# A change to a kernel

A Trainium2 kernel in raw Bass. Each change is traced through the code before it is run; then its result is given, and at the end why.

## The inputs

From the reference program:

~~~python
kernel_name = 'mk_gps_d1_gnn_r8_3be802'
~~~

The reference program's inputs, by name, type and shape:

~~~text
x: float32 [1250, 1024]
src: int32 [41250]
dst: int32 [41250]
L0_gnn_rms_w: float32 [1024]
L0_gnn_W_down: float32 [1024, 256]
L0_gnn_Wl: float32 [256, 256]
L0_gnn_Wr: float32 [256, 256]
L0_gnn_att: float32 [4, 64]
L0_gnn_W_up: float32 [256, 1024]
L0_mix_W_q: float32 [1024, 1024]
L0_mix_W_k: float32 [1024, 1024]
L0_mix_W_v: float32 [1024, 1024]
L0_ffn_gate_w: float32 [2, 1024]
L0_ffn_w1: float32 [2, 1024, 512]
L0_ffn_b1: float32 [2, 512]
L0_ffn_w2: float32 [2, 512, 1024]
L0_ffn_b2: float32 [2, 1024]
L0_ffn_sw1: float32 [1024, 512]
L0_ffn_sb1: float32 [512]
L0_ffn_sw2: float32 [512, 1024]
L0_ffn_sb2: float32 [1024]
~~~

## The kernel

This version passes the check below. Parts that the changes do not touch are left out, as marked.

~~~python
import numpy as np
import concourse.bass as bass
from concourse import mybir
from contextlib import ExitStack
f32, i32, bf16 = mybir.dt.float32, mybir.dt.int32, mybir.dt.bfloat16
ALU = mybir.AluOpType
ACT = mybir.ActivationFunctionType
AXX = mybir.AxisListType.X
N, D, HID, H, E = 1250, 1024, 256, 4, 41250
DH = HID // H
PR, T = 125, 10
NB, BR = 5, 250
KD = D // 128
G = 10
BLOCKS = E // G
EP = E // PR
QC = -(-(BLOCKS + N) // 128)
SLOTS = QC + T - 1
ROW = 125
ROWS = E // ROW
XLW, XRW = HID + H, HID + 2 * H
SUMW = HID + 2 * H + 1
RING = 4
PER_BUF = -(-G * XLW // SUMW)
BIG = 1.0e30
RNE = 12582912.0
NEG_SLOPE = 0.2
assert NB % 2 == 1 and KD // 2 == NB - 1
assert E == BLOCKS * G == PR * EP == ROWS * ROW and EP % G == 0 and QC == NB * KD + 2
class Steps:
    def __init__(self, eng, sem):
        self.eng, self.sem, self.done, self.turn = eng, sem, 0, 0
    def add(self, ins):
        ins.then_inc(self.sem, 1)
        self.done += 1
    def wait(self):
        self.eng.wait_ge(self.sem, self.turn + self.done)
    def link(self, ins):
        self.add(ins)
        self.wait()
    def enter(self, i, per):
        self.start, self.per, self.done = self.done, per, 0
        self.turn = i * per + self.start
    def leave(self, times):
        assert self.done == self.per, (self.done, self.per)
        self.done, self.turn = self.start + times * self.per, 0
def gps_layer(nc, x, src, dst, rms_w, W_down, Wl, Wr, att, W_up, W_q, W_k, W_v,
              gate_w, w1, b1, w2, b2, sw1, sb1, sw2, sb2, out):
    dram = lambda name, shape, dt=f32: nc.dram_tensor(name, shape, dt, kind="Internal").ap()
# ... lines 50 to 58 left out
    with ExitStack() as ctx:
        sb = lambda name, shape, dt=f32: ctx.enter_context(nc.sbuf_tensor(name, shape, dt))
        sem = lambda name: ctx.enter_context(nc.semaphore(name))
        WT = sb("WT", [128, 3 * KD * D])
        arena = sb("arena", [128, RING * G * XLW + G * HID])
        blk = sb("blk", [128, 6500])
        wraw = sb("wraw", [128, 2, D])
# ... lines 66 to 68 left out
        def third(a, n):
            return WT[:, 2 * KD * D + a:2 * KD * D + a + n]
# ... lines 71 to 75 left out
        shiftA, shiftB, before = (third(7632 + PR * i, PR)[0:PR] for i in range(3))
# ... lines 77 to 85 left out
        XL = arena[:, 0:RING * G * XLW].rearrange("p (r j w) -> p r j w", r=RING, j=G)
        msg = arena[:, RING * G * XLW:].rearrange("p (j f) -> p j f", j=G)
        XB = blk[:, 0:2000].rearrange("p (k r) -> p k r", k=KD)
        KVb = blk[:, 2000:4000].rearrange("p (k r) -> p k r", k=KD)
        QN = blk[:, 4000:6000 + BR]
        Qb = QN[:, 0:2000].rearrange("p (k r) -> p k r", k=KD)
        RH = arena[:, 0:QC * SUMW].rearrange("p (q w) -> p q w", q=QC)
        acc = blk[0:PR, 0:T * SUMW].rearrange("p (t w) -> p t w", t=T)
        RH_END = QC * SUMW
        def lane(a, *shape):
            n = int(np.prod(shape))
            v = arena[:, RH_END + a:RH_END + a + n]
            return v.rearrange("p (j w) -> p j w", w=shape[1]) if len(shape) == 2 else v
        ML = lane(0, QC, H)
        NL = lane(168, QC)
        PF = lane(210, QC + 1)
        FW = lane(254, QC, H)
        BW = lane(422, QC, H)
        FL = lane(590, QC, 9)
        FG = lane(968, QC, 9)
# ... lines 106 to 119 left out
        diff = sb("diff", [128, 128])
        ident = sb("ident", [128, 128])
        ones = sb("ones", [128, 128])
        onesb = sb("onesb", [PR, 128], bf16)
# ... lines 124 to 145 left out
        TAB = sb("TAB", [128, QC, 2 * G], i32)
        idx = sb("idx", [128, RING, G], i32)
        XR = sb("XR", [128, RING, XRW])
        bcol = sb("bcol", [128, 6], i32)
        tab_rows = sb("tab_rows", [128, 6, 2 * G], i32)
        ncol = sb("ncol", [128, RING], i32)
        pen = sb("pen", [128, RING, G])
        sc = sb("sc", [128, RING, G, H])
        mx = sb("mx", [128, H])
        oo = sb("oo", [128, 2, HID])
        MR = sb("MR", [128, QC, H])
        DN = sb("DN", [128, QC, H])
# ... lines 158 to 160 left out
        gwd = sb("gwd", [128, KD])
        b1s = sb("b1s", [128, 12])
        b2s = sb("b2s", [128, 3, KD])
        vb = sb("vb", [128, 2, BR])
        sq = sb("sq", [128, 2, 2 * BR])
        laneT = sq[:, :, :].rearrange("p a b -> p (a b)")[0:H, 0:774].rearrange("p (a l) -> p a l", a=6)
        part = sq[:, :, :].rearrange("p a b -> p (a b)").rearrange("p (k r) -> p k r", k=4)
        msk = vb[:, :, :]
        hot = vb[:, :, :].rearrange("p a b -> p (a b)")[:, 0:3 * PR].rearrange("p (k n) -> p k n", k=3)
        nrm = sb("nrm", [128, ROWS])
        gacc = sb("gacc", [128, KD])
        gpart = sb("gpart", [128, KD])
        flat = lambda t: t.rearrange("p a b -> p (a b)")
        src_sb = flat(oo[0:PR, :, :])[:, 0:EP].bitcast(i32)
        dst_sb = flat(vb[0:PR, :, :])[:, 0:EP].bitcast(i32)
        heads = nrm[:, 0:ROWS]
        heads_i = flat(sq[0:1, :, :])[:, 0:ROWS].bitcast(i32)
        slot_c = flat(sq[0:1, :, :])[:, ROWS:ROWS + SLOTS * (T - 1)].rearrange("p (s t) -> p s t", t=T - 1)
        hitA, hitB = (flat(XR[0:PR, :, :])[:, 420 * i:420 * i + 420].bitcast(bf16).rearrange("p (t q) -> p t q", t=T)
                      for i in range(2))
        yrow = [blk[0:PR, 5000:5000 + D].rearrange("p (k d) -> p k d", k=2),
                XR[0:PR, :, :].rearrange("p a b -> p (a b)")[:, 0:D].rearrange("p (k d) -> p k d", k=2)]
        ps = [ctx.enter_context(nc.psum_tensor(f"ps{i}", [128, 512], f32)) for i in range(8)]
        consts = sem("consts"); dv = sem("dv"); pl = sem("pl"); passed = sem("passed")
        ld_small = sem("ld_small"); ld_edges = sem("ld_edges"); ld_x = sem("ld_x"); ld_wd = sem("ld_wd")
        tab_ready = sem("tab_ready"); tab_stored = sem("tab_stored")
        heads_f = sem("heads_f"); heads_bc = sem("heads_bc"); rows_wanted = sem("rows_wanted")
        rows_here = sem("rows_here"); first_edges = sem("first_edges"); next_edges = sem("next_edges")
        unaligned = sem("unaligned"); unaligned_sums = sem("unaligned_sums"); hits = sem("hits")
        group_counts = sem("group_counts"); index_ready = sem("index_ready")
        wd_ready = sem("wd_ready"); var_ready = sem("var_ready"); std_ready = sem("std_ready")
        xn_ready = sem("xn_ready"); xT_pe = sem("xT_pe"); xT_act = sem("xT_act"); xT_dve = sem("xT_dve")
        xT_stored = sem("xT_stored"); hT_pe = sem("hT_pe"); hT_act = sem("hT_act"); lr_pe = sem("lr_pe")
        lr_act = sem("lr_act"); tabs_ready = sem("tabs_ready"); tabs_stored = sem("tabs_stored")
        w_ld = [sem("w_ld0"), sem("w_ld1")]
        wv_ld = [sem("wv_ld0"), sem("wv_ld1")]; half_pe = sem("half_pe"); half_act = sem("half_act")
        w_pe = sem("w_pe"); w_act = sem("w_act")
        tab_here = [sem(f"tab_here{k}") for k in range(6)]; edges_ready = sem("edges_ready")
        xl_here = [sem(f"xl_here{r}") for r in range(RING)]
        scores = sem("scores"); exps = sem("exps"); mul_act = sem("mul_act"); part_sums = sem("part_sums"); sums = sem("sums"); o_ready = sem("o_ready")
        o_stored = [sem("o_stored0"), sem("o_stored1")]
        xb_here = sem("xb_here"); kvq_pe = sem("kvq_pe"); sq_act = sem("sq_act")
        kv_dve = sem("kv_dve"); sq_pe = sem("sq_pe"); norm_act = sem("norm_act")
        block_dve = sem("block_dve"); q_stored = sem("q_stored")
        stats_stored = sem("stats_stored"); nodes_stored = sem("nodes_stored"); lanes_here = sem("lanes_here")
        ends_ready = sem("ends_ready"); ends_T = sem("ends_T"); carry_ready = sem("carry_ready")
        carry_back = sem("carry_back"); shift_ready = sem("shift_ready"); factor_act = sem("factor_act")
        factors_ready = sem("factors_ready"); factors_stored = sem("factors_stored")
        factors_here = sem("factors_here"); o_here = sem("o_here"); xl2_here = sem("xl2_here")
        hot_ready = sem("hot_ready"); apart = sem("apart"); rh_ready = sem("rh_ready"); slot_pe = sem("slot_pe"); acc_zero = sem("acc_zero"); slot_dve = sem("slot_dve")
        self_ready = sem("self_ready"); self_act = sem("self_act"); gnn_ready = sem("gnn_ready")
        gT_pe = sem("gT_pe"); gT_dve = sem("gT_dve")
        ff_w = sem("ff_w"); ff_small = sem("ff_small")
        xrow_here = sem("xrow_here"); q_here = sem("q_here"); slices_dve = sem("slices_dve"); x1_pe = sem("x1_pe"); x1_dve = sem("x1_dve"); mean_pe = sem("mean_pe")
        cen_dve = sem("cen_dve"); sqr_act = sem("sqr_act"); var_pe = sem("var_pe"); dev_act = sem("dev_act")
        x2_dve = sem("x2_dve"); gate_pe = sem("gate_pe"); mask_dve = sem("mask_dve"); h_pe = sem("h_pe")
        h_dve = sem("h_dve"); h_act = sem("h_act"); y_pe = sem("y_pe"); y_dve = sem("y_dve")
        yT_pe = sem("yT_pe"); yr_act = sem("yr_act"); yr_dve = sem("yr_dve"); out_stored = [sem("out_stored0"), sem("out_stored1")]
        block = ctx.enter_context(nc.Block())
        def alone(eng, s, value):
            eng.wait_ge(s, value)
            eng.sem_inc(passed)
        def chunk_of(slot, tile):
            return nc.s_assert_within(slot - tile, 0, QC - 1, skip_runtime_bounds_check_because=
                                      "tile t takes the slots from (its first chunk) + t up to (the next tile's) + t")
        @block.sync
        def _(sp):
            for s in (q_stored, *o_stored, *out_stored):
                sp.sem_inc(s)
            sp.dma_start(heads_i, dst[::ROW].rearrange("(a r) -> a r", a=1), allow_slow_non_contiguous=True).then_inc(ld_edges, 16)
            sp.dma_start(src_sb, src.rearrange("(p e) -> p e", p=PR)).then_inc(ld_edges, 16)
            sp.dma_start(dst_sb, dst.rearrange("(p e) -> p e", p=PR)).then_inc(ld_edges, 16)
            def load_w(r, W, to, done):
                sp.dma_start(to, W[bass.ds(r * 128, 128), :]).then_inc(done, 16)
            def load_rows_of_x(b):
                if b:
                    sp.wait_ge(ld_x, 16 * b)
                sp.dma_start(x_all[:, bass.ds(2 * b, 2), :], x[bass.ds(b * BR, BR), :].rearrange("(t p) d -> p t d", p=PR)).then_inc(ld_x, 16)
            for k in range(2):
# ... lines 240 to 264 left out
            def row_block(b, more_x=False, more_w=False):
                sp.wait_ge(xT_act, 2 * b + 2)
                sp.wait_ge(xT_dve, 2 * b + 2)
                sp.dma_start(xnT_d[bass.ds(b, 1)].rearrange("a p f -> (a p) f"),
                             xnTb.rearrange("p k r -> p (k r)")).then_inc(xT_stored, 16)
                if more_x:
                    load_rows_of_x(b + 3)
                if more_w:
                    for k in range(2):
                        alone(sp, half_pe, 4 * b + 2 * k + 2)
                        load_w(2 * b + 2 + k, W_q, raw[:, k, :], w_ld[k])
            def store_tables(b):
                alone(sp, tabs_ready, b + 1)
                rows = bass.ds(b * BR, BR)
                sp.dma_start(xl_tab[rows, :].rearrange("(t p) w -> p t w", p=PR), XLs[:, bass.ds(2 * b, 2), :]).then_inc(tabs_stored, 16)
                sp.dma_start(xr_tab[rows, :].rearrange("(t p) w -> p t w", p=PR), XRs[:, bass.ds(2 * b, 2), :]).then_inc(tabs_stored, 16)
# ... lines 281 to 299 left out
            def load_x(b):
                sp.dma_start(XB.rearrange("p k r -> p (k r)"),
                             xnT_d[bass.ds(b, 1)].rearrange("a p f -> (a p) f")).then_inc(xb_here, 16)
            def store_maxima(q):
                alone(sp, scores, q + 1)
                sp.dma_start(m_d[bass.ds(q * 128, 128), :],
                             MR[:, bass.ds(q, 1), :].rearrange("p a h -> p (a h)")).then_inc(stats_stored, 16)
            def store_sums(q, e):
                alone(sp, o_ready, 2 + q + 1)
                sp.dma_start(o_d[bass.ds(q, 1)].rearrange("a p f -> (a p) f"), oo[:, e % 2, :]).then_inc(o_stored[e % 2], 16)
            def edge_block(b, more):
                for e in range(KD):
                    store_sums(KD * b + e, e)
                    store_maxima(KD * b + e + 2)
                    if e == KD - 2 and more:
                        alone(sp, kvq_pe, 1 + KD * b + KD)
                        load_x(b + 1)
                alone(sp, norm_act, 1 + b + 1)
                sp.dma_start(q_d[bass.ds(b, 1)].rearrange("a p f -> (a p) f"), QN).then_inc(q_stored, 16)
            load_x(0)
            store_maxima(0)
            store_maxima(1)
            with sp.Fori(0, NB - 1) as b:
                edge_block(b, True)
            edge_block(NB - 1, False)
            sp.wait_ge(stats_stored, 16 * QC)
            sp.wait_ge(nodes_stored, 16)
            sp.dma_start(ML, m_d.rearrange("(l j) h -> l j h", j=QC)).then_inc(lanes_here, 16)
            sp.dma_start(NL, n_d.rearrange("(l j) a -> l (j a)", j=QC)).then_inc(lanes_here, 16)
            def load_sums(a, z):
                sp.dma_start(RH[:, a:z, 0:HID], o_d[a:z].rearrange("q p f -> p q f")).then_inc(o_here, 16)
            sp.wait_ge(o_stored[0], 1 + 16 * (QC // 2 - 1))
            sp.wait_ge(o_stored[1], 1 + 16 * (QC // 2 - 1))
            load_sums(2 * PER_BUF, QC - 2)
            store_sums(QC - 2, 0)
            load_sums(0, PER_BUF - 1)
            store_sums(QC - 1, 1)
            sp.wait_ge(o_stored[0], 1 + 16 * (QC // 2))
            sp.wait_ge(o_stored[1], 1 + 16 * (QC // 2))
            load_sums(PER_BUF - 1, 2 * PER_BUF)
            load_sums(QC - 2, QC)
            sp.wait_ge(q_stored, 1 + 16 * NB)
            sp.dma_start(XL2, xl_tab.rearrange("(t p) w -> p t w", p=PR)).then_inc(xl2_here, 16)
            sp.wait_ge(factors_ready, 1)
            sp.dma_start(f_d.rearrange("(l j) w -> l j w", j=QC), FL).then_inc(factors_stored, 16)
            sp.wait_ge(factors_stored, 16)
            sp.dma_start(FG, f_d.rearrange("(q p) w -> p q w", p=128)).then_inc(factors_here, 16)
            sp.dma_start(wraw[:, :, :], W_up.rearrange("(k p) d -> p k d", p=128)).then_inc(ff_w, 16)
            sp.wait_ge(kvq_pe, 1 + NB * KD)
            for e, w in enumerate((w1[0], w1[1], sw1)):
                sp.dma_start(w1s[:, e], w.rearrange("(k p) h -> p k h", p=128)).then_inc(ff_w, 16)
            for e, w in enumerate((w2[0], w2[1], sw2)):
                sp.dma_start(w2s[:, e], w.rearrange("(k p) d -> p k d", p=128)).then_inc(ff_w, 16)
            def load_rows(b):
                sp.dma_start(xrow, x[bass.ds(b * BR, BR), :].rearrange("(k p) d -> p k d", p=PR)).then_inc(xrow_here, 16)
            def load_q(b):
                sp.dma_start(qn, q_d[bass.ds(b, 1)].rearrange("a p f -> (a p) f")).then_inc(q_here, 16)
            def store_rows(b):
                for h in range(2):
                    alone(sp, yr_act, 1 + 2 * b + h + 1)
                    alone(sp, yr_dve, 1 + 2 * b + h + 1)
                    sp.dma_start(out[bass.ds(b * BR, BR), h * 512:h * 512 + 512].rearrange("(k p) d -> p k d", p=PR),
                                 yrow[h]).then_inc(out_stored[h], 16)
            sp.wait_ge(slot_dve, 3 + SLOTS)
            load_rows(0)
            load_q(0)
            def load_next(b):
                alone(sp, x1_pe, KD * b + KD)
                load_rows(b + 1)
                alone(sp, slices_dve, 3 * b + 2)
                load_q(b + 1)
            load_next(0)
            with sp.Fori(0, NB - 2) as b:
                load_next(b + 1)
                store_rows(b)
            store_rows(NB - 2)
            store_rows(NB - 1)
            for h in range(2):
                sp.wait_ge(out_stored[h], 1 + 16 * NB)
        @block.gpsimd
        def _(pool):
            g = nc.gpsimd
# ... lines 382 to 393 left out
            with pool.Fori(0, QC // 6) as i:
                at.enter(i, 2 * 6)
                for k in range(6):
                    at.add(g.tensor_copy(bcol[:, k:k + 1], bidx[:, bass.ds(6 * i + k, 1)]))
# ... lines 398 to 408 left out
            def gather(q, e):
                r = e % RING
                alone(pool, sums, q + 1)
                at.add(g.tensor_copy(idx[:, r, :], TAB[:, bass.ds(q, 1), 0:G].rearrange("p a w -> p (a w)")))
                at.add(g.tensor_copy(ncol[:, r:r + 1], nidx[:, bass.ds(q, 1)]))
                alone(pool, pl, at.turn + at.done)
                g.indirect_dma_start(XR[:, r, :], None, xr_tab[:, :],
                                     bass.IndirectOffsetOnAxis(ncol[:, r:r + 1], 0)).then_inc(xl_here[r], 16)
                for j in range(G):
                    g.indirect_dma_start(XL[:, r, j, :], None, xl_tab[:, :],
                                         bass.IndirectOffsetOnAxis(idx[:, r, j:j + 1], 0)).then_inc(xl_here[r], 16)
            with pool.Fori(0, NB) as b:
                at.enter(b, 2 * KD)
                for e in range(KD):
                    gather(KD * b + e, e)
            at.leave(NB)
            gather(NB * KD, 0)
            gather(NB * KD + 1, 1)
            pool.wait_ge(block_dve, 1 + NB)
            pool.wait_ge(q_stored, 1 + 16 * NB)
            g.memset(acc, 0.0).then_inc(acc_zero, 1)
            g.iota(iota_n, pattern=[[1, N]], base=0, channel_multiplier=0, allow_small_or_imprecise_dtypes=True).then_inc(consts, 1)
        @block.scalar
        def _(act):
            for s in (half_act, lr_act, hT_act, w_act, sq_act, norm_act, yr_act, o_ready, o_ready):
                act.sem_inc(s)
            a = nc.scalar
            def transposed_rows(w, i, done):
                for k in range(2):
                    alone(act, w_pe, done + 2 * i + k + 1)
                    for h in range(2):
                        last = a.copy(wt[:, w, 4 * h:4 * h + 4, bass.ds((2 * i + k) * 128, 128)],
                                      ps[2 * k + h][:, :].rearrange("p (k r) -> p k r", k=4))
                    last.then_inc(w_act, 1)
            def half_row(b, c):
                k, h = c // 2, c % 2
                alone(act, half_pe, 4 * b + c + 1)
                a.copy(wt[:, 1, 4 * h:4 * h + 4, bass.ds((2 * b + k) * 128, 128)],
                       ps[7][:, :].rearrange("p (k r) -> p k r", k=4)).then_inc(half_act, 1)
            def deviation(b):
                act.wait_ge(var_ready, b + 1)
                a.activation(vr[:, 1], vr[:, 0], ACT.Sqrt).then_inc(std_ready, 1)
            def copy_rows(b, first=False):
                if not first:
                    alone(act, xT_stored, 16 * b)
                    alone(act, hT_pe, b)
                for k in range(2):
                    act.wait_ge(xT_pe, 4 * b + 2 * k + 1)
                    a.copy(xnTb[:, 0:4, PR * k:PR * k + PR],
                           ps[2 * k][:, 0:4 * PR].rearrange("p (k r) -> p k r", k=4)).then_inc(xT_act, 1)
            def copy_hidden(b):
                alone(act, lr_pe, 1 + 2 * b)
                act.wait_ge(hT_pe, b + 1)
                a.copy(hTb, ps[4][:, 0:2 * BR].rearrange("p (k r) -> p k r", k=2)).then_inc(hT_act, 1)
            def scale_rows(b):
                for k in range(2):
                    alone(act, lr_pe, 1 + 2 * b + k + 1)
                    for to, cut in ((XLs, slice(0, HID)), (XRs, slice(HID, 2 * HID))):
                        last = a.mul(to[:, bass.ds(2 * b + k, 1), 0:HID].rearrange("p a d -> p (a d)"),
                                     ps[5 + k][0:PR, cut], rms[:, bass.ds(b, 1), k])
                    last.then_inc(lr_act, 1)
# ... lines 470 to 477 left out
            def row_block(b, ahead):
                half_row(b, 0)
                copy_hidden(b)
                half_row(b, 1)
                copy_rows(b + 1)
                half_row(b, 2)
                scale_rows(b)
                half_row(b, 3)
                if ahead:
                    deviation(b + 2)
# ... lines 488 to 496 left out
            def weigh(q, e):
                r = e % RING
                act.wait_ge(scores, q + 1)
                a.activation(sc[:, r], sc[:, r], ACT.Exp).then_inc(exps, 1)
                act.wait_ge(exps, q + 1)
                for j in range(G):
                    for h in range(H):
                        m = XL[:, r, j, h * DH:h * DH + DH]
                        last = a.mul(m, m, sc[:, r, j, h:h + 1])
                last.then_inc(mul_act, 1)
            def take_sum(q, e, stored):
                alone(act, o_stored[e % 2], 1 + 16 * stored)
                act.wait_ge(sums, RING + q + 1)
                a.copy(oo[:, e % 2, :], ps[5 + e % 2][:, 0:HID]).then_inc(o_ready, 1)
            weigh(0, 0)
            weigh(1, 1)
            with act.Fori(0, NB) as b:
                for e in range(KD):
                    u, k = KD * b + e, e % 2
                    take_sum(u, e, 4 * b + e // 2)
                    if e == 0:
                        alone(act, block_dve, 1 + b)
                        alone(act, q_stored, 1 + 16 * b)
                    if e >= 2:
# ... lines 521 to 548 left out
            def squares(b, odd):
                act.wait_ge(cen_dve, b + 1)
                a.activation(sqT, x2T[odd], ACT.Square).then_inc(sqr_act, 1)
            def deviations(b, first=False):
                if not first:
                    alone(act, x2_dve, b)
                act.wait_ge(var_pe, b + 1)
                a.activation(nrm[:, 0:BR], ps[2][:, 0:BR], ACT.Sqrt, bias=eps[:, :]).then_inc(dev_act, 1)
# ... lines 557 to 578 left out
        def _(dve):
            for s in (block_dve, kv_dve, slot_dve, slot_dve, slot_dve, y_dve, yr_dve):
                dve.sem_inc(s)
            v = nc.vector
            at = Steps(dve, dv)
            TT, TS, STT, RED = v.tensor_tensor, v.tensor_scalar, v.scalar_tensor_tensor, v.tensor_reduce
# ... lines 585 to 588 left out
            dve.wait_ge(consts, 5)
            TS(ident[:, :], diff[:, :], 0.0, None, ALU.is_equal)
            TS(shiftA, diff[0:PR, 0:PR], -1.0, None, ALU.is_equal)
            TS(shiftB, diff[0:PR, 0:PR], float(PR - 1), None, ALU.is_equal)
# ... lines 593 to 598 left out
            at.link(TT(cmp1, ps[7][0:PR, None, 0:ROWS].to_broadcast([PR, T, ROWS]),
                       nid[:, :, None].to_broadcast([PR, T, ROWS]), ALU.is_lt))
            at.link(RED(ix[:, 0, 0:T], cmp1, AXX, ALU.add))
            at.link(TS(ix[:, 1, 0:T], ix[:, 0, 0:T], -1.0, 0.0, ALU.add, ALU.max))
            v.tensor_copy(ridx[:, :], ix[:, 1, 0:T]).then_inc(rows_wanted, 1)
# ... lines 604 to 627 left out
            def copy_rows(b):
                for k in range(2):
                    dve.wait_ge(xT_pe, 4 * b + 2 * k + 2)
                    v.tensor_copy(xnTb[:, 4:8, PR * k:PR * k + PR],
                                  ps[2 * k + 1][:, 0:4 * PR].rearrange("p (k r) -> p k r", k=4)).then_inc(xT_dve, 1)
            heads_view = lambda ap: ap.rearrange("p t (h d) -> p t h d", h=H)
            all_t = lambda ap: ap[:, None, :].to_broadcast([PR, 2, HID])
            def tables(b):
                xl, xr = (t[:, bass.ds(2 * b, 2), :] for t in (XLs, XRs))
                alone(dve, lr_act, 1 + 2 * b + 2)
                at.link(TT(tmpX, xl[:, :, 0:HID], all_t(att2[0:PR]), ALU.mult))
                at.link(RED(lin[:, 0], heads_view(tmpX), AXX, ALU.add))
                at.link(TT(tmpX, xr[:, :, 0:HID], all_t(att2[0:PR]), ALU.mult))
                at.link(RED(lin[:, 1], heads_view(tmpX), AXX, ALU.add))
                at.link(TT(tmpX, xr[:, :, 0:HID], xl[:, :, 0:HID], ALU.add))
                at.link(STT(tmpX, tmpX, 0.0, all_t(att8[0:PR]), ALU.max, ALU.mult))
                at.link(RED(lin[:, 2], heads_view(tmpX), AXX, ALU.add))
                at.link(TT(lin[:, 3], lin[:, 0], lin[:, 1], ALU.add))
                at.add(TT(lin[:, 4], lin[:, 2], lin[:, 3], ALU.add))
# ... lines 647 to 658 left out
            v.memset(ix[:, 2, T:], float(E))
            at.link(RED(ix[:, 0, 0:T], cmp1[:, :, 0:ROW], AXX, ALU.add))
            STT(ix[:, 2, 0:T], ix[:, 1, 0:T], float(ROW), ix[:, 0, 0:T], ALU.mult, ALU.add).then_inc(first_edges, 1)
            dve.wait_ge(first_edges, 1)
            first = ix[:, 2, 0:T]
            def floor_div(to, a, d, margin, w):
                at.link(TS(ix[:, w, 0:T], a, 1.0 / d, -margin, ALU.mult, ALU.add))
                at.link(TS(to, ix[:, w, 0:T], RNE, -RNE, ALU.add, ALU.add))
# ... lines 667 to 691 left out
            at.link(TT(slot_c, cols[0:1, 0:SLOTS, None].to_broadcast([1, SLOTS, T - 1]),
                       thr[:, None, :].to_broadcast([1, SLOTS, T - 1]), ALU.is_ge))
            at.link(RED(slot_t[:, :], slot_c, AXX, ALU.add))
            v.tensor_copy(slot_i[:, :], slot_t[:, :])
            dve.wait_ge(group_counts, 1)
            at.link(TT(uns[:, 0], gid[:, :], ps[4][:, QC:2 * QC], ALU.subtract))
            at.link(TS(uns[:, 1], uns[:, 0], BLOCKS - 0.5, None, ALU.is_lt))
            TS(bidx[:, 0:QC], uns[:, 0], float(BLOCKS - 1), None, ALU.min)
            at.link(TT(ngf[:, :], uns[:, 1], ps[4][:, 0:QC], ALU.mult))
            at.link(TS(ngf[:, :], ngf[:, :], -1.0, None, ALU.add))
            TS(nidx[:, :], ngf[:, :], 0.0, None, ALU.max).then_inc(index_ready, 1)
            copy_rows(0)
            dve.wait_ge(tab_stored, 16)
            normalise_rows(1)
            def next_rows(b):
                alone(dve, xT_stored, 16 * b + 16)
                alone(dve, hT_pe, b + 1)
                copy_rows(b + 1)
            with dve.Fori(0, NB - 2) as b:
                at.enter(b, 20)
                next_rows(b)
                normalise_rows(b + 2)
                tables(b)
            at.leave(NB - 2)
            next_rows(NB - 2)
            tables(NB - 2)
            tables(NB - 1)
            def score(q, e, uses):
                r = e % RING
                s = sc[:, r]
                dve.wait_ge(xl_here[r], 16 * (G + 1) * uses)
                at.add(TT(pen[:, r, :], TAB[:, bass.ds(q, 1), G:2 * G].rearrange("p a w -> p (a w)"), ngf[:, bass.ds(q, 1)].to_broadcast([128, G]), ALU.not_equal))
                at.link(TT(msg, XL[:, r, :, 0:HID], XR[:, r, None, 0:HID].to_broadcast([128, G, HID]), ALU.add))
                at.link(STT(msg, msg, 0.0, att8[:, None, :].to_broadcast([128, G, HID]), ALU.max, ALU.mult))
                at.link(RED(s, msg.rearrange("p j (h d) -> p j h d", h=H), AXX, ALU.add))
                at.link(TT(s, s, XL[:, r, :, HID:], ALU.add))
                at.link(TT(s, s, XR[:, r, None, HID:HID + H].to_broadcast([128, G, H]), ALU.add))
                at.link(STT(s, pen[:, r, :, None].to_broadcast([128, G, H]), -BIG, s, ALU.mult, ALU.add))
                at.link(RED(mx[:, :], s.rearrange("p j h -> p h j"), AXX, ALU.max))
                at.link(TT(MR[:, bass.ds(q, 1), :].rearrange("p a h -> p (a h)"), mx[:, :], XR[:, r, HID + H:], ALU.max))
                TT(s, s, MR[:, bass.ds(q, 1), :].to_broadcast([128, G, H]), ALU.subtract).then_inc(scores, 1)
            def message(q, e):
                r = e % RING
                x = XL[:, r, :, 0:HID]
                dve.wait_ge(exps, q + 1)
                at.add(RED(DN[:, bass.ds(q, 1), :].rearrange("p a h -> p (a h)"), sc[:, r].rearrange("p j h -> p h j"),
                            AXX, ALU.add))
                dve.wait_ge(mul_act, q + 1)
                at.link(TT(x[:, 0:5], x[:, 0:5], x[:, 5:10], ALU.add))
                TT(x[:, 0:2], x[:, 0:2], x[:, 2:4], ALU.add).then_inc(part_sums, 1)
            dve.wait_ge(edges_ready, 1)
            score(0, 0, 1)
            score(1, 1, 1)
            message(0, 0)
            with dve.Fori(0, NB) as b:
                at.enter(b, KD * 11 + 3)
                for e in range(KD):
                    u = KD * b + e
                    score(u + 2, e + 2, 2 * b + (e + 2) // RING + 1)
                    message(u + 1, e + 1)
                    if e == 0:
                        alone(dve, block_dve, 1 + b)
                    dve.wait_ge(sq_act, 1 + u + 1)
                    TT(KVb[:, e, :], ps[e % 2][:, 0:BR], vb[:, e % 2, :], ALU.mult).then_inc(kv_dve, 1)
                dve.wait_ge(norm_act, 1 + b + 1)
                at.link(TS(nrm[:, 0:BR], nrm[:, 0:BR], 1e-12, None, ALU.max))
                at.link(v.reciprocal(nrm[:, 0:BR], nrm[:, 0:BR]))
                for e in range(KD):
                    last = STT(KVb[:, e, :], KVb[:, e, :], 1.0, nrm[:, 0:BR], ALU.mult, ALU.mult, accum_out=gpart[:, e:e + 1])
                at.link(last)
                TT(gacc[:, :], gacc[:, :], gpart[:, :], ALU.add).then_inc(block_dve, 1)
            at.leave(NB)
            message(NB * KD + 1, 1)
            at.link(TS(gacc[:, :], gacc[:, :], 1.0 / N, None, ALU.mult))
            dve.wait_ge(lanes_here, 32)
            v.memset(PF[:, 0:1], -BIG)
            v.memset(PF[:, QC:], -BIG)
            v.tensor_copy(ends[:, 2, :], NL[:, 0:1].to_broadcast([128, H]))
            v.tensor_copy(ends[:, 3, :], NL[:, QC - 1:QC].to_broadcast([128, H]))
            TT(edge_pen[:, 0], NL, NL[:, 0:1].to_broadcast([128, QC]), ALU.is_equal)
            TT(edge_pen[:, 1], NL, NL[:, QC - 1:QC].to_broadcast([128, QC]), ALU.is_equal)
            at.link(TT(PF[:, 1:QC], NL[:, 1:QC], NL[:, 0:QC - 1], ALU.is_equal))
            TS(edge_pen, edge_pen, BIG, -BIG, ALU.mult, ALU.add)
            at.link(TS(PF[:, 1:QC], PF[:, 1:QC], BIG, -BIG, ALU.mult, ALU.add))
            for h in range(H):
                v.tensor_tensor_scan(FW[:, :, h], PF[:, 0:QC], ML[:, :, h], -BIG, ALU.add, ALU.max)
                last = v.tensor_tensor_scan(BW[:, ::-1, h], PF[:, 1:QC + 1][:, ::-1], ML[:, ::-1, h], -BIG, ALU.add, ALU.max)
            at.link(last)
            v.tensor_copy(ends[:, 0, :], FW[:, QC - 1, :])
            v.tensor_copy(ends[:, 1, :], BW[:, 0, :]).then_inc(ends_ready, 1)
            dve.wait_ge(ends_T, 1)
            eT = ps[3][0:H, :].rearrange("p (a l) -> p a l", a=4)
            joined, single, sf, sb_ = laneT[:, 0, :], laneT[:, 1, 0:128], laneT[:, 2, :], laneT[:, 3, :]
            lastN = laneT[:, 4, 0:128]
            v.memset(joined, -BIG)
            v.memset(sf[:, 0:1], -BIG)
            v.memset(sb_[:, 128:129], -BIG)
            at.link(v.tensor_copy(lastN, eT[:, 3]))
            TT(single, lastN, eT[:, 2], ALU.is_equal)
            at.link(TT(joined[:, 1:128], lastN[:, 0:127], eT[:, 2, 1:128], ALU.is_equal))
            TS(single, single, BIG, -BIG, ALU.mult, ALU.add)
            at.link(TS(joined[:, 1:128], joined[:, 1:128], BIG, -BIG, ALU.mult, ALU.add))
            TT(laneT[:, 5, 0:128], single, joined[:, 1:129], ALU.add)
            at.link(TT(lastN, single, joined[:, 0:128], ALU.add))
            v.tensor_tensor_scan(sf[:, 1:129], lastN, eT[:, 0], -BIG, ALU.add, ALU.max)
            at.link(v.tensor_tensor_scan(sb_[:, 0:128][:, ::-1], laneT[:, 5, 0:128][:, ::-1], eT[:, 1, ::-1], -BIG, ALU.add, ALU.max))
            TT(lastN, sf[:, 0:128], joined[:, 0:128], ALU.add)
            TT(laneT[:, 5, 0:128], sb_[:, 1:129], joined[:, 1:129], ALU.add).then_inc(carry_ready, 1)
            dve.wait_ge(carry_back, 1)
            at.link(v.tensor_copy(carry.rearrange("p a h -> p (a h)"), ps[4][:, 0:3 * H]))
            wide = lambda ap: ap.to_broadcast([128, QC, H])
            at.link(TT(FW, FW, BW, ALU.max))
            for d in range(2):
                at.link(TT(BW, wide(edge_pen[:, d, :, None]), wide(carry[:, None, d, :]), ALU.add))
                at.link(TT(FW, FW, BW, ALU.max))
            TT(FL[:, :, 0:H], ML, FW, ALU.subtract).then_inc(shift_ready, 1)
            at.link(v.tensor_copy(PF[:, 0:1], carry[:, 2, 0:1]))
            at.link(TS(FL[:, :, 2 * H:], PF[:, 0:QC, None], -0.5, None, ALU.is_lt))
            TT(FL[:, :, H:2 * H], FW, wide(FL[:, :, 2 * H:]), ALU.mult)
            dve.wait_ge(factor_act, 1)
            v.memset(edge_pen[:, 0, 0:1], 0.0).then_inc(factors_ready, 1)
            dve.wait_ge(factors_here, 16)
            dve.wait_ge(o_here, 16 * 4)
            r4 = RH[:, :, 0:HID].rearrange("p q (h d) -> p q h d", h=H)
            TT(RH[:, :, HID:HID + H], DN[:, :, :], FG[:, :, 0:H], ALU.mult)
            v.tensor_copy(RH[:, :, HID + H:], FG[:, :, H:])
            def scale_sums(q, n):
                w = bass.ds(q, n)
                TT(r4[:, w], r4[:, w], FG[:, w, 0:H, None].to_broadcast([128, n, H, DH]), ALU.mult).then_inc(rh_ready, 1)
            def add_slots(i, ahead):
                if ahead:
                    scale_sums(3 * i + 6, 3)
                for k in range(3):
                    s = 3 * i + k
                    t0 = dve.value_load(slot_i[0:1, bass.ds(s, 1)], min_val=0, max_val=T - 1)
                    at_t = acc[:, bass.ds(t0, 1), :].rearrange("p a w -> p (a w)")
                    alone(dve, slot_dve, 3 + s)
                    dve.wait_ge(slot_pe, 3 + s + 1)
                    TT(at_t, at_t, ps[k][0:PR, 0:SUMW], ALU.add).then_inc(slot_dve, 1)
            scale_sums(0, 6)
            dve.wait_ge(acc_zero, 1)
            with dve.Fori(0, QC // 3 - 2) as i:
                add_slots(i, True)
            with dve.Fori(QC // 3 - 2, SLOTS // 3) as i:
                add_slots(i, False)
            dve.wait_ge(slot_dve, 3 + SLOTS)
            has = acc[:, :, SUMW - 1:SUMW]
            wide = lambda ap: ap.to_broadcast([PR, T, H])
            at.link(TS(es[:, 1, :, 0:1], has, -1.0, 1.0, ALU.mult, ALU.add))
            at.link(TT(es[:, 0], esel[:, :, :], wide(es[:, 1, :, 0:1]), ALU.mult))
            at.link(TT(es[:, 1], es[:, 0], acc[:, :, HID + H:HID + 2 * H], ALU.add))
            TT(es[:, 0], esel[:, :, :], es[:, 1], ALU.subtract).then_inc(self_ready, 1)
            dve.wait_ge(self_act, 1)
            dve.wait_ge(xl2_here, 16)
            x4 = XL2[:, :, 0:HID].rearrange("p t (h d) -> p t h d", h=H)
            a4 = acc[:, :, 0:HID].rearrange("p t (h d) -> p t h d", h=H)
            per_head = lambda ap: ap[:, :, :, None].to_broadcast([PR, T, H, DH])
            TT(es[:, 1], es[:, 0], acc[:, :, HID:HID + H], ALU.add)
            at.link(TT(x4, x4, per_head(es[:, 0]), ALU.mult))
            at.link(TS(es[:, 1], es[:, 1], 1e-16, None, ALU.add))
            at.link(v.reciprocal(es[:, 0], es[:, 1]))
# ... lines 853 to 863 left out
            def normalise_q(b, half):
                if half == 0:
                    alone(dve, q_here, 16 * (b + 1))
                    at.link(TS(q_norm, q_norm, 1e-12, None, ALU.max))
                    at.link(v.reciprocal(q_norm, q_norm))
                q = qT[:, 4 * half:4 * half + 4]
                at.link(TT(q, q, q_norm[:, None, :].to_broadcast([128, 4, BR]), ALU.mult))
            def residual(b, odd, e):
                dve.wait_ge(x1_pe, KD * b + e + 1)
                STT(x1T[odd][:, e], qT[:, e], gacc[:, e:e + 1], ps[3 + e % 2][:, 0:BR], ALU.mult, ALU.add).then_inc(x1_dve, 1)
            def add_slices(s):
                at.link(TT(part, s[:, 0:4], s[:, 4:8], ALU.add))
                at.link(TT(part[:, 0:2], part[:, 0:2], part[:, 2:4], ALU.add))
                TT(part[:, 0], part[:, 0], part[:, 1], ALU.add).then_inc(slices_dve, 1)
            def centre(b, odd):
                dve.wait_ge(x1_dve, KD * b + KD)
                add_slices(x1T[odd])
                dve.wait_ge(mean_pe, b + 1)
                TT(x2T[odd], x1T[odd], ps[5][:, None, 0:BR].to_broadcast([128, KD, BR]), ALU.subtract).then_inc(cen_dve, 1)
            def sum_squares(b):
                dve.wait_ge(sqr_act, b + 1)
                add_slices(sqT)
            def normalise(b, odd):
                dve.wait_ge(dev_act, b + 1)
                at.link(v.reciprocal(nrm[:, 0:BR], nrm[:, 0:BR]))
                TT(x2T[odd], x2T[odd], nrm[:, None, 0:BR].to_broadcast([128, KD, BR]), ALU.mult).then_inc(x2_dve, 1)
            def gate_sums(b, odd):
                dve.wait_ge(x2_dve, b + 1)
                at.link(TS(part[:, 0], x2T[odd][:, 0], gwd[:, 0:1], None, ALU.mult))
                for k in range(1, KD):
                    ins = STT(part[:, 0], x2T[odd][:, k], gwd[:, k:k + 1], part[:, 0], ALU.mult, ALU.add)
                    if k < KD - 1:
                        at.link(ins)
                ins.then_inc(slices_dve, 1)
            def masks(b, hidden):
                if hidden is not None:
                    alone(dve, h_dve, hidden)
                dve.wait_ge(gate_pe, b + 1)
                TS(msk[:, 0, :], ps[5][:, 0:BR], 0.0, None, ALU.is_le)
                TS(msk[:, 1, :], ps[5][:, 0:BR], 0.0, None, ALU.is_gt).then_inc(mask_dve, 1)
# ... lines 904 to 937 left out
            with dve.Fori(0, NB // 2) as i:
                at.enter(i, 2 * 16)
                for odd in range(2):
                    feed_forward(2 * i + odd, odd, True)
# ... lines 942 to 944 left out
        def _(pe):
            for s in (kvq_pe, lr_pe, slot_pe, slot_pe, slot_pe, *([sums] * RING)):
                pe.sem_inc(s)
            mm = nc.tensor.matmul
            def chain(out_ap, pairs, start=True, stop=True):
                for n, (l, r) in enumerate(pairs):
                    last = mm(out_ap, l, r, start=start and n == 0, stop=stop and n == len(pairs) - 1)
                return last
# ... lines 953 to 955 left out
            def transpose_row(k, src):
                for c in range(KD):
                    last = nc.tensor.transpose(ps[2 * k + c // 4][:, (c % 4) * 128:(c % 4) * 128 + 128],
                                               src[:, k, c * 128:c * 128 + 128], ident[:, :])
                last.then_inc(w_pe, 1)
            def transpose_half(b, c):
                k, h = c // 2, c % 2
                if h == 0:
                    alone(pe, w_ld[k], 16 * (KD // 2 + b + 1))
                alone(pe, half_act, 1 + 4 * b + c)
                for n in range(4):
                    last = nc.tensor.transpose(ps[7][:, n * 128:n * 128 + 128],
                                               raw[:, k, (4 * h + n) * 128:(4 * h + n) * 128 + 128], ident[:, :])
                last.then_inc(half_pe, 1)
            def transpose_rows(b, first=False):
                for k in range(2):
                    for h in range(2):
                        if h == 0:
                            pe.wait_ge(xn_ready, 2 * b + k + 1)
                            if not first:
                                alone(pe, xT_act, 2 * b)
                                alone(pe, xT_dve, 2 * b)
                        for c in range(4):
                            last = nc.tensor.transpose(ps[2 * k + h][:, c * PR:c * PR + PR],
                                                       wraw[0:PR, k, (4 * h + c) * 128:(4 * h + c) * 128 + 128], ident[0:PR, 0:PR])
                        last.then_inc(xT_pe, 1)
            def hidden(b, h):
                if h == 0:
                    alone(pe, xT_act, 2 * b + 2)
                    alone(pe, xT_dve, 2 * b + 2)
                    alone(pe, hT_act, 1 + b)
                last = chain(ps[4][:, h * BR:h * BR + BR], [(wd[:, k, h * 128:h * 128 + 128], xnTb[:, k, :]) for k in range(KD)])
                if h == 1:
                    last.then_inc(hT_pe, 1)
            def left_right(b):
                alone(pe, hT_act, 1 + b + 1)
                alone(pe, lr_act, 1 + 2 * b)
                for k in range(2):
                    hb = [hTb[:, c, k * PR:k * PR + PR] for c in range(2)]
                    chain(ps[5 + k][0:PR, 0:HID], [(hb[c], wl[:, c, :]) for c in range(2)])
                    chain(ps[5 + k][0:PR, HID:], [(hb[c], wr[:, c, :]) for c in range(2)]).then_inc(lr_pe, 1)
            with pe.Fori(0, KD // 2) as i:
                for k in range(2):
                    alone(pe, w_ld[k], 16 * (i + 1))
                    alone(pe, w_act, 1 + 2 * i)
                    transpose_row(k, raw)
            pe.wait_ge(w_act, 1 + KD)
            transpose_rows(0, first=True)
            pe.wait_ge(first_edges, 1)
            chain(ps[6][0:PR, 0:T], [(shiftA, ix[:, 2, 0:T]), (shiftB, ix[:, 2, 1:T + 1])]).then_inc(next_edges, 1)
            pe.wait_ge(unaligned, 1)
            mm(ps[5][0:PR, 0:T], before, ix[:, 7, 0:T], start=True, stop=True)
            mm(ps[5][0:PR, 16:16 + T], ones[0:PR, 0:PR], ix[:, 7, 0:T], start=True, stop=True).then_inc(unaligned_sums, 1)
            pe.wait_ge(hits, 1)
            chain(ps[4][:, 0:2 * QC], [p for t in range(T) for p in
                  ((stepR[:, t, :], hitA[:, t, :]), (onesb[:, :], hitB[:, t, :]))]).then_inc(group_counts, 1)
            pe.wait_ge(wd_ready, 1)
            pe.wait_ge(index_ready, 1)
            with pe.Fori(0, NB - 1) as b:
                hidden(b, 0)
                transpose_half(b, 0)
                hidden(b, 1)
                transpose_half(b, 1)
                transpose_rows(b + 1)
                transpose_half(b, 2)
                left_right(b)
                transpose_half(b, 3)
            hidden(NB - 1, 0)
            hidden(NB - 1, 1)
            left_right(NB - 1)
            with pe.Fori(0, KD // 2) as i:
                for k in range(2):
                    alone(pe, wv_ld[k], 16 * (i + 1))
                    alone(pe, w_act, 1 + KD + 2 * i + k - 1)
                    transpose_row(k, wraw)
            pe.wait_ge(w_act, 1 + 2 * KD)
            pe.wait_ge(half_act, 1 + 2 * KD)
            def sum_messages(q, e):
                alone(pe, o_ready, 2 + q - 1)
                alone(pe, part_sums, q + 1)
                chain(ps[5 + e % 2][:, 0:HID], [(ident[:, :], XL[:, e % RING, j, 0:HID]) for j in (0, 1, 4)]).then_inc(sums, 1)
            with pe.Fori(0, NB) as b:
                alone(pe, xb_here, 16 * (b + 1))
                for e in range(KD):
                    k = e % 2
                    freed = KD * b + (0 if e < 2 else e - 1)
                    alone(pe, sq_act, 1 + freed)
                    alone(pe, kv_dve, 1 + freed)
                    for w, to in ((0, ps[k][:, 0:BR]), (1, ps[k][:, BR:2 * BR]), (2, ps[2 + k][:, 0:BR])):
                        last = chain(to, [(wt[:, w, c, e * 128:e * 128 + 128], XB[:, c, :]) for c in range(KD)])
                        if w == 0:
                            sum_messages(KD * b + e, e)
                    last.then_inc(kvq_pe, 1)
                    for s in ([e - 1] if e else []) + ([e] if e == KD - 1 else []):
                        alone(pe, sq_act, 1 + KD * b + s + 1)
                        if s == 0:
                            alone(pe, norm_act, 1 + b)
                        last = mm(ps[4][:, 0:2 * BR], ones[:, :], sq[:, s % 2, :], start=s == 0, stop=s == KD - 1)
                        last.then_inc(sq_pe, 1)
            sum_messages(NB * KD, 0)
            sum_messages(NB * KD + 1, 1)
            pe.wait_ge(norm_act, 1 + NB)
            pe.wait_ge(ends_ready, 1)
            for i in range(4):
                last = nc.tensor.transpose(ps[3][0:H, i * 128:i * 128 + 128], ends[:, i, :], ident[:, :])
            last.then_inc(ends_T, 1)
            pe.wait_ge(carry_ready, 1)
            for i, a in enumerate((4, 5, 0)):
                last = nc.tensor.transpose(ps[4][:, i * H:i * H + H], laneT[:, a, 0:128], ident[0:H, 0:H])
            last.then_inc(carry_back, 1)
            def slots(i, scaled):
                alone(pe, rh_ready, scaled)
                for k in range(3):
                    s = 3 * i + k
                    t0 = pe.value_load(slot_i[0:1, bass.ds(s, 1)], min_val=0, max_val=T - 1)
                    alone(pe, slot_dve, 3 + s - 2)
                    alone(pe, hot_ready, s + 1)
                    mm(ps[k][0:PR, 0:SUMW], hot[:, k, :], RH[:, bass.ds(chunk_of(s, t0), 1), :].rearrange("p a w -> p (a w)"), start=True, stop=True).then_inc(slot_pe, 1)
            with pe.Fori(0, QC // 3 - 2) as i:
                slots(i, i + 1)
            with pe.Fori(QC // 3 - 2, SLOTS // 3) as i:
                slots(i, QC // 3 - 1)
            for b in range(NB):
# ... lines 1079 to 1081 left out
                for h in range(2):
                    for k in range(2):
                        last = nc.tensor.transpose(ps[3 + b % 2][:, h * BR + k * PR:h * BR + k * PR + PR],
                                                   acc[:, 2 * b + k, h * 128:h * 128 + 128], ident[0:PR, 0:PR])
                last.then_inc(gT_pe, 1)
            pe.wait_ge(gT_dve, NB)
            pe.wait_ge(ff_w, 16 * 7)
            def residual(b, e, first=False):
                if e >= 2 or not first:
                    alone(pe, x1_dve, KD * b + e - 1)
                to = ps[3 + e % 2]
                cut = slice(e * 128, e * 128 + 128)
                mm(to[:, 0:PR], xrow[:, 0, cut], ident[0:PR, 0:PR], start=True, stop=False)
                mm(to[:, PR:BR], xrow[:, 1, cut], ident[0:PR, 0:PR], start=False, stop=False)
                chain(to[:, 0:BR], [(wraw[:, k, cut], gT[:, k, bass.ds(b * BR, BR)]) for k in range(2)], start=False).then_inc(x1_pe, 1)
            def over_lanes(step, to, weights, done):
                alone(pe, slices_dve, step)
                mm(to[:, 0:BR], weights[:, :], part[:, 0], start=True, stop=True).then_inc(done, 1)
# ... lines 1100 to 1102 left out
            def feed_forward(b, odd, more):
                alone(pe, x2_dve, b + 1)
                alone(pe, y_dve, 1 + KD * b)
                for j in range(12):
# ... lines 1107 to 1109 left out
                    elif j >= 10:
                        alone(pe, h_act, 12 * b + j - 1)
                    chain(ps[j % 2][:, 0:BR], [(w1s[:, x, k, c:c + 128], x2T[odd][:, k]) for k in range(KD)]).then_inc(h_pe, 1)
                    if more and j < KD:
                        if j == 0:
# ... lines 1115 to 1118 left out
                for e in range(KD):
# ... lines 1120 to 1124 left out
                    if e == 0:
                        chain(ps[0][:, 0:BR], steps[:11], stop=False)
                        alone(pe, h_act, 12 * b + 12)
                        chain(ps[0][:, 0:BR], steps[11:], start=False).then_inc(y_pe, 1)
                    else:
                        chain(ps[e % 2][:, 0:BR], steps).then_inc(y_pe, 1)
                    if more and e == 0:
                        variance(b + 1)
                    if more and e == 3:
                        gate(b + 1)
                for h in range(2):
                    alone(pe, y_dve, 1 + KD * b + 4 * h + 4)
                    for k, copied in enumerate((yr_act, yr_dve)):
                        alone(pe, copied, 1 + 2 * b + h)
                        for c in range(4):
                            last = nc.tensor.transpose(ps[6 + k][0:PR, c * 128:c * 128 + 128],
                                                       x1T[odd][:, 4 * h + c, k * PR:k * PR + PR], ident[:, :])
                        last.then_inc(yT_pe, 1)
            pe.wait_ge(xrow_here, 16)
# ... lines 1144 to 1152 left out
_INS = ["x", "src", "dst", "L0_gnn_rms_w", "L0_gnn_W_down", "L0_gnn_Wl", "L0_gnn_Wr", "L0_gnn_att", "L0_gnn_W_up",
        "L0_mix_W_q", "L0_mix_W_k", "L0_mix_W_v", "L0_ffn_gate_w", "L0_ffn_w1", "L0_ffn_b1", "L0_ffn_w2",
        "L0_ffn_b2", "L0_ffn_sw1", "L0_ffn_sb1", "L0_ffn_sw2", "L0_ffn_sb2"]
def kernel(**inputs):
# ... lines 1157 to 1162 left out
    for name in _INS:
        a = _np.ascontiguousarray(inputs[name])
        arrays[f"in_{name}_dram"] = a
        args.append(nc.dram_tensor(f"in_{name}_dram", a.shape, _mybir.dt.from_np(a.dtype), kind="ExternalInput").ap())
    args.append(nc.dram_tensor("out_0_dram", (1250, 1024), _mybir.dt.float32, kind="ExternalOutput").ap())
# ... lines 1168 to 1171 left out
~~~

## The check

Each version is built for the chip and then run in the instruction-level simulator with its race detector on. The run must end, and the outputs must be finite and agree with the reference within bounds. A version can fail by a data race, a semaphore race, a deadlock, NaN or inf, wrong values, a read of memory that it has not written, or a refusal by the build. The simulator fills memory that was never written with NaN and refuses most reads of bytes that still belong to an earlier tile. The race detector takes semaphore waits and drains, with what follows from them, as order. Queue order serves between TensorE's matmuls and transposes, except in the row-tile case below; on another engine it does not order a compute instruction's write after an earlier compute instruction's read, whatever the distance. It also counts as data races, when nothing orders them, two engines on one PSUM bank and 32-partition quadrant, reads included; two matmuls from different row tiles of one tiling mode into one bank and quadrant; and two Pool instructions in which different Q7 cores both read or both write the same 16 partitions, the cores being counted from each operand's start partition. A wait on an engine's compute instruction covers its earlier compute instructions. Most reads of SBUF or PSUM bytes last written under another tensor's name are refused, padding included.

## Change 1, to the kernel above

~~~diff
--- before.py
+++ after.py
@@ -197,7 +197,7 @@
         w_pe = sem("w_pe"); w_act = sem("w_act")
         tab_here = [sem(f"tab_here{k}") for k in range(6)]; edges_ready = sem("edges_ready")
         xl_here = [sem(f"xl_here{r}") for r in range(RING)]
-        scores = sem("scores"); exps = sem("exps"); mul_act = sem("mul_act"); part_sums = sem("part_sums"); sums = sem("sums"); o_ready = sem("o_ready")
+        scores = sem("scores"); exps = sem("exps"); mul_act = sem("mul_act"); denominators = sem("denominators"); sums = sem("sums"); o_ready = sem("o_ready")
         o_stored = [sem("o_stored0"), sem("o_stored1")]
         xb_here = sem("xb_here"); kvq_pe = sem("kvq_pe"); sq_act = sem("sq_act")
         kv_dve = sem("kv_dve"); sq_pe = sem("sq_pe"); norm_act = sem("norm_act")
@@ -339,6 +339,7 @@
             load_sums(PER_BUF - 1, 2 * PER_BUF)
             load_sums(QC - 2, QC)
             sp.wait_ge(q_stored, 1 + 16 * NB)
+            sp.wait_ge(block_dve, 1 + NB)
             sp.dma_start(XL2, xl_tab.rearrange("(t p) w -> p t w", p=PR)).then_inc(xl2_here, 16)
             sp.wait_ge(factors_ready, 1)
             sp.dma_start(f_d.rearrange("(l j) w -> l j w", j=QC), FL).then_inc(factors_stored, 16)
@@ -732,19 +733,15 @@
                 TT(s, s, MR[:, bass.ds(q, 1), :].to_broadcast([128, G, H]), ALU.subtract).then_inc(scores, 1)
             def message(q, e):
                 r = e % RING
-                x = XL[:, r, :, 0:HID]
                 dve.wait_ge(exps, q + 1)
-                at.add(RED(DN[:, bass.ds(q, 1), :].rearrange("p a h -> p (a h)"), sc[:, r].rearrange("p j h -> p h j"),
-                            AXX, ALU.add))
-                dve.wait_ge(mul_act, q + 1)
-                at.link(TT(x[:, 0:5], x[:, 0:5], x[:, 5:10], ALU.add))
-                TT(x[:, 0:2], x[:, 0:2], x[:, 2:4], ALU.add).then_inc(part_sums, 1)
+                RED(DN[:, bass.ds(q, 1), :].rearrange("p a h -> p (a h)"), sc[:, r].rearrange("p j h -> p h j"),
+                    AXX, ALU.add).then_inc(denominators, 1)
             dve.wait_ge(edges_ready, 1)
             score(0, 0, 1)
             score(1, 1, 1)
             message(0, 0)
             with dve.Fori(0, NB) as b:
-                at.enter(b, KD * 11 + 3)
+                at.enter(b, KD * 9 + 3)
                 for e in range(KD):
                     u = KD * b + e
                     score(u + 2, e + 2, 2 * b + (e + 2) // RING + 1)
@@ -762,6 +759,7 @@
                 TT(gacc[:, :], gacc[:, :], gpart[:, :], ALU.add).then_inc(block_dve, 1)
             at.leave(NB)
             message(NB * KD + 1, 1)
+            dve.wait_ge(block_dve, 1 + NB)
             at.link(TS(gacc[:, :], gacc[:, :], 1.0 / N, None, ALU.mult))
             dve.wait_ge(lanes_here, 32)
             v.memset(PF[:, 0:1], -BIG)
@@ -810,6 +808,7 @@
             TT(FL[:, :, H:2 * H], FW, wide(FL[:, :, 2 * H:]), ALU.mult)
             dve.wait_ge(factor_act, 1)
             v.memset(edge_pen[:, 0, 0:1], 0.0).then_inc(factors_ready, 1)
+            dve.wait_ge(denominators, QC)
             dve.wait_ge(factors_here, 16)
             dve.wait_ge(o_here, 16 * 4)
             r4 = RH[:, :, 0:HID].rearrange("p q (h d) -> p q h d", h=H)
@@ -1032,8 +1031,8 @@
             pe.wait_ge(half_act, 1 + 2 * KD)
             def sum_messages(q, e):
                 alone(pe, o_ready, 2 + q - 1)
-                alone(pe, part_sums, q + 1)
-                chain(ps[5 + e % 2][:, 0:HID], [(ident[:, :], XL[:, e % RING, j, 0:HID]) for j in (0, 1, 4)]).then_inc(sums, 1)
+                alone(pe, mul_act, q + 1)
+                chain(ps[5 + e % 2][:, 0:HID], [(ident[:, :], XL[:, e % RING, j, 0:HID]) for j in range(G)]).then_inc(sums, 1)
             with pe.Fori(0, NB) as b:
                 alone(pe, xb_here, 16 * (b + 1))
                 for e in range(KD):
~~~

### Trace

**Step 1. Hunks, in order.**
- Semaphores: `part_sums` becomes `denominators`; the total is unchanged.
- sync: adds `sp.wait_ge(block_dve, 1 + NB)` before the `XL2` load.
- DVE `message`: both in-place adds on `XL` and the `mul_act` wait go. The `DN` reduction now increments `denominators`, not `dv`.
- DVE loop: per-trip count `KD * 11 + 3` becomes `KD * 9 + 3`.
- DVE after the loop: new waits `block_dve >= 1 + NB` before the `gacc` scaling, and `denominators >= QC` before `DN` is used.
- PE `sum_messages`: waits on `mul_act`, and chains j = 0..9 instead of 0, 1, 4, into `ps[5 + e % 2]`.

**Step 2. Counts.** QC = NB*KD + 2 = 42. `score` holds one `at.add` (pen) and eight `at.link` (two on msg, RED s, two adds, STT, RED mx, MR), so 9. `message` now adds none. The block tail adds TS, reciprocal and `at.link(last)`, so 3. 8*9+3 = 75 equals the declared `per`, and `leave` asserts equality. `denominators`: message(0), then u+1 for u = 0..39 gives 1..40, then message(41): 42 increments, which meets `wait_ge(denominators, QC)` exactly.

**Step 3. Arithmetic of the new chain.** Before, slot 0 held (0+5)+(2+7), slot 1 held (1+6)+(3+8), slot 4 held 4+9. Ten direct terms give the same sum. Is every j written before PE reads it? `weigh` multiplies all G = 10 rows and all H heads, and `last.then_inc(mul_act, 1)` covers the earlier ACT instructions. `mul_act` starts at 0, so q = 0 waits for 1, q = 20 for 21, q = 41 for 42. Operands are fp32 in SBUF with 256 columns, inside one 2 KiB bank; the first has start set and the tenth stop. PE still waits `o_ready >= 2 + q - 1`, meaning take_sum(q-2) is finished with that bank.

**Step 4. Does the sc ring lose an order?** ACT's multiplications read `sc[:, r]`, and DVE score(q+4) overwrites it. The removed `mul_act` wait used to order this on DVE. At q = 0: score(4) waits `xl_here[0] >= 16*11*2`. gather(4) on Pool waited `sums >= 5`. `sums` begins at 4, so 5 means sum(0), which PE ran after `mul_act >= 1`. The path ACT, PE, Pool, DMA, DVE covers it. A middle case, q = 20: score(24) follows gather(24), with `sums >= 25`, hence sum(20). The last case is score(41), after sum(37). Nothing in printed lines writes `sc` later.

DVE's own pair is the `DN` reduction reading `sc` and `RED(s, ...)` of score(q+4) writing it. Queue order alone does not serve. Between them stand score(q+2) and score(q+3), whose `at.link` waits on `dv` cover earlier DVE instructions, message(q) included. The ACT Exp on q+4 comes after `scores >= q+5`, also later than message(q).

**Step 5. XL and XR refill.** gather(q+4) overwrites both after sum(q). DVE reads of them end in score(q), before `scores`; ACT waits `scores`, then `mul_act`, then PE `sums`. DVE no longer touches `XL` after the score. This order is complete.

**Step 6. What else leaned on `part_sums`?** message(u) completing used to tell PE, and through `sums` ACT and sync, that DVE had passed score(u+1) and the KV product TT(u-2). Consumers are taken in turn.
- `ps[k]` in the KV part: PE has its own `alone(pe, kv_dve, 1 + freed)`; at u = 10 it waits 10, which is TT(8) complete.
- `vb[:, e % 2]`, written by ACT in lines left out: take_sum(u) follows PE's sum(u), which follows the `kv_dve` wait covering TT(u-2). For e < 2, `freed` = 8b covers the whole previous block. The order survives through PE.
- `nrm`: ACT waits `block_dve >= 1 + b` at e = 0.
- `acc`: Pool waits `block_dve` and `q_stored` itself.

**Step 7. Sync at the end.** Formerly sum(41) implied message(41), hence the DVE tail of block 4. Which loads depended on that?
- `ML`, `NL`: arena 11130 upward, in the msg area from 10400. Sync waits all 42 maxima stores, so `scores` 42, after the last msg read.
- load_sums(20, 40): elements 5300..10600, buffers 2 and 3 and the start of msg. The `o_stored` waits at 1+16*20 imply sums of 0..39, so PE is finished with q = 38 and 39; DVE finished at their scores.
- load_sums(0, 9): up to 2385, buffer 0, after `o_ready` for q = 40. load_sums(9, 20): 2385..5300, after q = 41 is stored.
- `XL2`: its placement is left out; if it lies over `KVb`, the DVE tail matters. The new `block_dve >= 6` covers that tail: the counter starts at 1 and each block's last TT adds one. DVE reaches it without any later sync action, since the stores ACT needs precede this wait, so no cycle arises.
- W_up, w1 and w2 loads come after `factors_ready`, past all DVE work concerned.

**Step 8. DVE tail.** `TT(gacc...)` then `TS(gacc...)` is a read after write on one engine. The Trainium skill's VectorE page says the drain does not make that safe. message(41) used to link between them; now `dve.wait_ge(block_dve, 1 + NB)` closes it. `DN` read in the `RH` product is preceded by the `denominators` wait. The other values were linked inside `score`. `KVb[:, 7]` into the STT pass is covered by the TS and reciprocal links.

**Step 9. Later reuse on ACT and Pool.** `hot` is a view of `vb`, and its producer is left out. Did it rely on message(41) covering TT(39)'s read of `vb`? The printed node iota `iota_n` is written by Pool only after `block_dve >= 1 + NB`; a producer comparing with it inherits that order, though the unseen line cannot settle it. The placement of `edge_pen`, `ends` and `carry` is also left out. If one lay over `sc`, the lost `mul_act` wait before the lane phase would matter; no printed line puts it there.

`laneT` lies in `sq`. DVE writes it after `ends_T`, which PE signals after `norm_act >= 1 + NB`, so earlier users are covered.

**Step 10. Deadlock and semaphore races.** PE's sum(u) needs weigh(u), which follows score(u); fewer dependencies stand than before. `mul_act` comes from ACT only and `denominators` from DVE only. The printed lines leave no user of `part_sums`.

**Step 11. Weighing.** No fault follows from the printed lines. The riskiest new access is PE reading all ten `XL` rows straight after ACT, with DVE no longer aware of ACT's `sc` reads; `alone(pe, mul_act, q + 1)` closes the first and `alone(pool, sums, q + 1)` with `xl_here` closes the second. The lost tail orders are replaced by the two `block_dve` waits and the `denominators` wait. The forecast is a pass, with residual doubt over unprinted aliases.

Verdict before the run: it passes the check (chance of passing: 88 in 100).

### Result

The version passed the check. It also gave the right result on a Trainium2 chip.

## Why change 1 passed

A near version failed with a data race:

~~~text
RaceCondition: Single-core race (core 0)
READ(gacc) without proper synchronization with prior op WRITE(gacc) which is DVE instruction #761, but this READ is only synchronized with DVE instructions through #760.
Prior Instruction I-3539 : DVE TensorTensor wait:S[dv]>=R[DVE_tmp_3536] out=[dt.float32@gacc_set:[[8, 128], [1, 8]]] in=[dt.float32@gacc_set:[[8, 128], [1, 8]], dt.float32@gpart_set:[[8, 128], [1, 8]]] op=AluOpType.add  update:S[block_dve]++1
[cut]
~~~

From that version to this one:

~~~diff
--- before.py
+++ after.py
@@ -340,4 +340,5 @@
             load_sums(QC - 2, QC)
             sp.wait_ge(q_stored, 1 + 16 * NB)
+            sp.wait_ge(block_dve, 1 + NB)
             sp.dma_start(XL2, xl_tab.rearrange("(t p) w -> p t w", p=PR)).then_inc(xl2_here, 16)
             sp.wait_ge(factors_ready, 1)
@@ -759,4 +760,5 @@
             at.leave(NB)
             message(NB * KD + 1, 1)
+            dve.wait_ge(block_dve, 1 + NB)
             at.link(TS(gacc[:, :], gacc[:, :], 1.0 / N, None, ALU.mult))
             dve.wait_ge(lanes_here, 32)
@@ -807,4 +809,5 @@
             dve.wait_ge(factor_act, 1)
             v.memset(edge_pen[:, 0, 0:1], 0.0).then_inc(factors_ready, 1)
+            dve.wait_ge(denominators, QC)
             dve.wait_ge(factors_here, 16)
             dve.wait_ge(o_here, 16 * 4)
~~~

The place most easily broken is the tail of the DVE stream. The last block ends with `TT(gacc[:, :], gacc[:, :], gpart[:, :], ALU.add).then_inc(block_dve, 1)`, and `at.link(TS(gacc[:, :], ...))` reads `gacc` shortly after. In the kernel before the change only `message(NB * KD + 1, 1)` stood between them. Its `at.link(TT(x[:, 0:5], ...))` waited on a later DVE instruction and so covered the earlier add. The change removes that link, and the new `RED` waits for nothing that covers the add.

`dve.wait_ge(block_dve, 1 + NB)` restores the order: `block_dve` starts at 1, gains one per block, and reaches 6 only with the fifth add.

The near version lacks that line. Its message names the write I-3539, the `gacc` add with `update:S[block_dve]++1`, as DVE instruction #761, while the read of `gacc` is ordered only through #760. The reader is not named; it is likely the `1.0 / N` scaling.

The rule comes from the message, and the VectorE page agrees: the drain does not make a same-engine read-after-write safe.

The main path holds too. `alone(pe, mul_act, q + 1)` puts PE's ten-row chain after ACT's products, and `sums` gates the refill of `XL`.

The trace in hindsight. Step 8 decided it: it found the add and scaling of `gacc`, the link lost from message(41), and the wait that replaces it. The near run confirms this.

Step 11 is false in "The lost tail orders are replaced by the two `block_dve` waits and the `denominators` wait". No order on `DN` was lost: `at.link(TS(gacc[:, :], ...))` is issued after message(41) and its wait covers the `DN` reduction, long before `RH` is formed. That the version without the `denominators` wait would pass is not run.

The recounted figures hold: 9 per score, 75 per trip, 42 increments, 5300..10600, `block_dve` 6.

Step 7 on `XL2` and step 9 on `hot`, `edge_pen`, `ends` and `carry` rested on left-out lines. The pass settles for the checker that no race arises there, but not where `XL2` lies.

To carry over. When a change removes a linked instruction from a DVE sequence, list each earlier DVE write that its wait covered and each later DVE read of those bytes, especially after the last loop trip, and find the wait that now orders each pair.
